# Rescheduling a three-hop graph kernel: early pipeline order on the engines, pad clearing, weight loads, and the exactness check divided between two engines

A Trainium2 kernel in raw Bass, reviewed for correctness before it was run.

## The reference

~~~python
import numpy as np
import jax
import jax.numpy as jnp
def _softmax(x, axis=-1):
    return jax.nn.softmax(x, axis=axis)
def _gelu(x):
    return jax.nn.gelu(x, approximate=True)
def _silu(x):
    return jax.nn.silu(x)
def _sigmoid(x):
    return jax.nn.sigmoid(x)
def _layernorm(x, axis=-1, eps=1e-05):
    m = jnp.mean(x, axis=axis, keepdims=True)
    v = jnp.var(x, axis=axis, keepdims=True)
    return (x - m) / jnp.sqrt(v + eps)
def _scatter_add(tgt, idx, src, axis=0):
    return tgt.at[idx].add(src)
def _segment_sum(src, seg, n):
    return jax.ops.segment_sum(src, seg, n)
kernel_name = 'mk_adj_resnorm_d1_adj_r2_8c29f2'
def setup_inputs(seed: int=0):
    np.random.seed(seed)
    _w = jnp.asarray
    def _rec_inputs():
        import jax
        import jax.numpy as jnp
        _gk = jax.random.key(seed)
        x = -0.000929 + 1 * jax.random.normal(jax.random.fold_in(_gk, 1), (1354, 128), jnp.float32)
        _a = jax.random.bernoulli(jax.random.fold_in(_gk, 2), 0.00295421, (1354, 1354))
        _af = _a.astype(jnp.float32)
        adj = _af
        return (x, adj)
    x, adj = _rec_inputs()
    def _L0_gnn_setup():
        import jax, jax.numpy as jnp
        import numpy as np
        N = 4096
        F_IN = 128
        FILTERS = 128
        EDGE_PROB = 0.004
        key = jax.random.key(seed)
        k_x, k_a, k_w1, k_w2, k_w3 = jax.random.split(key, 5)
        x = jax.random.normal(k_x, (N, F_IN), dtype=jnp.float32)
        A = (jax.random.uniform(k_a, (N, N)) < EDGE_PROB).astype(jnp.float32)
        scale = 1.0 / np.sqrt(F_IN)
        W1 = jax.random.normal(k_w1, (F_IN, FILTERS), dtype=jnp.float32) * scale
        W2 = jax.random.normal(k_w2, (F_IN, FILTERS), dtype=jnp.float32) * scale
        W3 = jax.random.normal(k_w3, (F_IN, FILTERS), dtype=jnp.float32) * scale
        return {'x': x, 'A': A, 'W1': W1, 'W2': W2, 'W3': W3}
    _L0_gnn_all = _L0_gnn_setup()
    _L0_gnn_in = {k: v for k, v in _L0_gnn_all.items() if k in ('W1', 'W2', 'W3')}
    del _L0_gnn_all
    return {'x': x, 'adj': adj, 'L0_gnn_W1': _L0_gnn_in['W1'], 'L0_gnn_W2': _L0_gnn_in['W2'], 'L0_gnn_W3': _L0_gnn_in['W3']}
def reference(x, adj, L0_gnn_W1, L0_gnn_W2, L0_gnn_W3):
    import jax
    import jax.numpy as jnp
    def _L0_gnn_ref(x, A, W1, W2, W3):
        import jax, jax.numpy as jnp
        import numpy as np
        N = 4096
        F_IN = 128
        FILTERS = 128
        EDGE_PROB = 0.004
        A2 = A @ A
        A3 = A2 @ A
        f1 = A @ x @ W1
        f2 = A2 @ x @ W2
        f3 = A3 @ x @ W3
        return (f1 + f2 + f3) / 3.0
    x = _layernorm(x + _L0_gnn_ref(x, adj, L0_gnn_W1, L0_gnn_W2, L0_gnn_W3), axis=-1)
    return x
_drawn_inputs = setup_inputs
def setup_inputs(seed=0):
    import zlib
    import numpy as np
    out = dict(_drawn_inputs(seed))
    spreads = {}
    factors = {}
    for name, (base, spread) in spreads.items():
        noise = np.random.default_rng([zlib.crc32(name.encode()), seed]).standard_normal(out[name].shape)
        drawn = base * np.exp(spread * noise) if base else spread * noise
        out[name] = jnp.asarray(drawn.astype(out[name].dtype))
    for name, factor in factors.items():
        out[name] = (out[name] * factor).astype(out[name].dtype)
    return out
~~~

## The kernel before

This version passed the check below.

~~~python
from contextlib import ExitStack
import concourse.bass as bass
from concourse import mybir
F32 = mybir.dt.float32
F32R = mybir.dt.float32r
BF16 = mybir.dt.bfloat16
U16 = mybir.dt.uint16
I32 = mybir.dt.int32
ALU = mybir.AluOpType
ACT = mybir.ActivationFunctionType
AX = mybir.AxisListType
P = 128
Q = 32
G = P // Q
EPS = 1e-5
LEAD = 2
WARM = 6
SLOTS = 4
def gnn_resnorm(nc: bass.Bass, x: bass.AP, adj: bass.AP, w1: bass.AP, w2: bass.AP, w3: bass.AP, out: bass.AP):
    N, F = x.shape
    T = -(-N // (G * Q))
    SPAN = T * Q
    TAIL = N - (G - 1) * SPAN
    TF = TAIL // Q
    REST = TAIL - TF * Q
    assert F == P and 0 < REST and TF < T
    with ExitStack() as ctx:
        def sb(name, shape, dt):
            return ctx.enter_context(nc.sbuf_tensor(name, shape, dt))
        def sem(name):
            return ctx.enter_context(nc.semaphore(name))
        a_nat = sb("a_nat", [P, T, G, SPAN], F32)
        NT = 2
        a_turned = sb("a_turned", [P, NT, T, P], F32)
        a_t = sb("a_t", [P, T, T, P], F32R)
        x_sb = sb("x_sb", [P, T, F], F32)
        x_t = sb("x_t", [P, T, 2, P], F32R)
        w_sb = sb("w_sb", [P, 3, F], F32)
        w_pair = sb("w_pair", [P, 3, 2, F], F32R)
        v_even = sb("v_even", [P, T, 2, F], F32R)
        v_odd = sb("v_odd", [P, T, 2, F], F32R)
        v = [v_even, v_odd, v_even]
        ident = sb("ident", [P, P], F32)
        ones = sb("ones", [P, 1], F32)
        warm = sb("warm", [P, 512], BF16)
        eps = sb("eps", [P, 1], F32)
        t0_sb = sb("t0_sb", [P, 2, 2, F], F32)
        u0_sb = sb("u0_sb", [P, 2, 2, F], F32)
        t_sb = sb("t_sb", [P, SLOTS, F], F32)
        u_sb = sb("u_sb", [P, SLOTS, F], F32)
        y_sb = sb("y_sb", [P, T, F], F32)
        stats = sb("stats", [P, T, 6], F32)
        moments = sb("moments", [P, T, 2], F32)
        std = sb("std", [P, T], F32)
        rstd = sb("rstd", [P, T], F32)
        shift = sb("shift", [P, T], F32)
        low_out = sb("low_out", [P, G * SPAN], BF16)
        low_sum = sb("low_sum", [P, T], F32)
        low_all = sb("low_all", [P, 1], F32)
        flag = sb("flag", [1, 1], I32)
        g_factor = [sb(f"g_factor{i}", [P, T, F], F32) for i in range(2)]
        g_xt = sb("g_xt", [P, 2, P], F32R)
        a_stage = a_turned[:, 0, :, :]
        a_rows = a_turned[:, 1, :, :].rearrange("p s m -> p (s m)")
        bank = [ctx.enter_context(nc.psum_tensor(f"bank{i}", [P, 512], F32)) for i in range(8)]
        xt_ps, v0_ps = bank[0:2], bank[2:4]
        XB = 4
        XG = [(a, min(a + XB, T)) for a in range(0, T, XB)]
        VG = [(a, min(a + 2, T)) for a in range(0, T, 2)]
        def bank_of(n):
            return 4 + n % 4 if n < T else (n - T) % 8
        last_user = {}
        previous = []
        for n in range(3 * T):
            previous.append(last_user.get(bank_of(n)))
            last_user[bank_of(n)] = n
        order = []
        AHEAD = 4
        begun = [0] * AHEAD
        for t in range(T):
            order.append((t, 0, T))
            i = t - (T - 1 - AHEAD)
            if 0 <= i < AHEAD:
                begun[i] = t - 1
                order.append((T + i, 0, begun[i]))
        order += [(T + i, begun[i], T - 1) for i in range(AHEAD)]
        order += [(T + i, T - 1, T) for i in range(AHEAD)]
        order += [(n, 0, T) for n in range(T + AHEAD, 2 * T)]
        order += [(2 * T + i, 0, T - 1) for i in range(2)]
        order += [(2 * T + i, T - 1, T) for i in range(2)]
        order += [(n, 0, T) for n in range(2 * T + 2, 3 * T)]
        early = {2 + 3 * k: k for k in range(LEAD)}
        checks = {T + 1 + (3 * k) // 2: k for k in range(T)}
        verdict = max(checks) + 1
        assert len(checks) == T and verdict + 2 < 3 * T and len(early) == LEAD and max(early) < len(VG)
        warm_ready, ident_ready, pads_ready, consts_ready = map(sem, ("warm_ready", "ident_ready", "pads_ready", "consts_ready"))
        x_in, w_in, w_high, w_ready = map(sem, ("x_in", "w_in", "w_high", "w_ready"))
        a_in = [sem(f"a_in{t}") for t in range(T)]
        xt_done, xt_high, xt_ready = map(sem, ("xt_done", "xt_high", "xt_ready"))
        v0_done, v0_part, v0_sum, v0_high, v0_ready = map(sem, ("v0_done", "v0_part", "v0_sum", "v0_high", "v0_ready"))
        at_turned, at_ready = map(sem, ("at_turned", "at_ready"))
        mm_done, part_ready, sum_ready, high_ready, low_ready = map(
            sem, ("mm_done", "part_ready", "sum_ready", "high_ready", "low_ready"))
        lowsum_ready, lowall_ready, flag_done, flag_ready = map(sem, ("lowsum_ready", "lowall_ready", "flag_done", "flag_ready"))
        stats_ready, mom_ready, std_ready, rstd_ready, shift_ready, y_ready, out_done = map(
            sem, ("stats_ready", "mom_ready", "std_ready", "rstd_ready", "shift_ready", "y_ready", "out_done"))
        g_rows, g_at, g_x, g_mm, g_part, g_sum = map(sem, ("g_rows", "g_at", "g_x", "g_mm", "g_part", "g_sum"))
        x_dmas = []
        for g in range(G):
            e = T if g < G - 1 else TF
            x_dmas.append((x_sb[g * Q:(g + 1) * Q, 0:e, :],
                           x[g * SPAN:g * SPAN + e * Q, :].rearrange("(t c) f -> c t f", c=Q)))
        x_dmas.append((x_sb[(G - 1) * Q:(G - 1) * Q + REST, TF, :], x[N - REST:N, :]))
        def a_dmas(t):
            got = []
            for g in range(G):
                w = SPAN if g < G - 1 else TAIL
                hs = G if t < TF else G - 1
                rows = bass.AP(tensor=adj.tensor, offset=adj.offset + t * Q * N + g * SPAN,
                               ap=[[N, Q], [SPAN * N, hs], [1, w]])
                got.append((a_nat[g * Q:(g + 1) * Q, t, 0:hs, 0:w], rows))
                if t == TF:
                    got.append((a_nat[g * Q:g * Q + REST, t, G - 1, 0:w],
                                adj[N - REST:N, g * SPAN:g * SPAN + w]))
            return got
        out_dmas = []
        for a, b in ((0, 5), (5, TF)):
            for g in range(G):
                out_dmas.append((b, out[g * SPAN + a * Q:g * SPAN + b * Q, :].rearrange("(t c) f -> c t f", c=Q),
                                 y_sb[g * Q:(g + 1) * Q, a:b, :]))
        out_dmas.append((TF + 1, out[N - REST:N, :], y_sb[(G - 1) * Q:(G - 1) * Q + REST, TF, :]))
        for t in range(TF, T):
            rows = bass.AP(tensor=out.tensor, offset=out.offset + t * Q * F, ap=[[SPAN * F, G - 1], [F, Q], [1, F]])
            out_dmas.append((t + 1, rows, y_sb[0:(G - 1) * Q, t, :]))
        block = ctx.enter_context(nc.Block())
        @block.sync
        def _(sp):
            for dst, src in x_dmas:
                if dst.shape[0] == REST:
                    sp.wait_ge(pads_ready, 1)
                sp.dma_start(dst, src).then_inc(x_in, 16)
            for t in range(T):
                for dst, src in a_dmas(t):
                    if dst.shape[0] == REST:
                        sp.wait_ge(pads_ready, 2)
                    sp.dma_start(dst, src).then_inc(a_in[t], 16)
            for need, dst, src in out_dmas:
                sp.wait_ge(y_ready, need)
                sp.dma_start(dst, src).then_inc(out_done, 16)
            sp.wait_ge(flag_ready, 1)
            general = sp.value_load(flag[0:1, 0:1], min_val=0, max_val=1)
            with sp.If(general > 0):
                sp.wait_ge(y_ready, 2 * T)
                for _, dst, src in out_dmas:
                    sp.dma_start(dst, src).then_inc(out_done, 16)
                sp.wait_ge(out_done, 32 * len(out_dmas))
            sp.wait_ge(out_done, 16 * len(out_dmas))
        @block.gpsimd
        def _(pool):
            for i, w in enumerate((w1, w2, w3)):
                pool.dma_start(w_sb[:, i, :], w).then_inc(w_in, 16)
            nc.gpsimd.memset(x_sb[(G - 1) * Q:, TF:, :], 0.0).then_inc(pads_ready, 1)
            pool.wait_ge(pads_ready, 1)
            nc.gpsimd.memset(a_nat[:, TF:, G - 1, :], 0.0).then_inc(pads_ready, 1)
            pool.wait_ge(pads_ready, 2)
            nc.gpsimd.memset(ident[:], 0.0).then_inc(ident_ready, 1)
            pool.wait_ge(ident_ready, 1)
            nc.gpsimd.affine_select(out=ident[:], in_=ident[:], compare_op=ALU.not_equal, fill=1.0, base=0,
                                    pattern=[[-1, P]], channel_multiplier=1).then_inc(ident_ready, 1)
            pool.wait_ge(ident_ready, 2)
            nc.gpsimd.memset(a_nat[(G - 1) * Q:, 0:TF, :, TAIL:], 0.0).then_inc(pads_ready, 1)
            pool.wait_ge(pads_ready, 3)
            nc.gpsimd.memset(a_nat[(G - 1) * Q:, TF:, 0:G - 1, TAIL:], 0.0).then_inc(pads_ready, 1)
            pool.wait_ge(pads_ready, 4)
            pool.wait_ge(w_high, 1)
            nc.gpsimd.tensor_tensor(w_pair[:, :, 1, :], w_sb[:, :, :], w_pair[:, :, 0, :].bitcast(F32),
                                    ALU.subtract).then_inc(w_ready, 1)
            for i, (a, b) in enumerate(VG):
                pool.wait_ge(v0_high, i + 1)
                nc.gpsimd.tensor_tensor(v[0][:, a:b, 1, :], u0_sb[:, i % 2, 0:b - a, :], v[0][:, a:b, 0, :].bitcast(F32),
                                        ALU.subtract).then_inc(v0_ready, 1)
            for n in range(2 * T):
                p, t = divmod(n, T)
                pool.wait_ge(high_ready, n + 1)
                nc.gpsimd.tensor_tensor(v[p + 1][:, t, 1, :], u_sb[:, n % SLOTS, :], v[p + 1][:, t, 0, :].bitcast(F32),
                                        ALU.subtract).then_inc(low_ready, 1)
        @block.scalar
        def _(act):
            def store_at(t):
                act.wait_ge(at_turned, t + 1)
                nc.scalar.activation(a_t[:, t, :, :], a_turned[:, t % NT, :, :], ACT.Copy).then_inc(at_ready, 1)
            def check_low(t):
                if t:
                    act.wait_ge(lowsum_ready, t)
                lows = a_nat[:, t, :, :].rearrange("p h j -> p (h j)").bitcast(U16)[:, 0:2 * G * SPAN:2]
                nc.scalar.activation(low_out[:, :], lows, ACT.Copy,
                                     accum_out=low_sum[:, t:t + 1]).then_inc(lowsum_ready, 1)
            act.wait_ge(consts_ready, 1)
            nc.scalar.activation(std[:, 0:1], eps[:, :], ACT.Sqrt)
            act.wait_ge(w_in, 48)
            nc.scalar.activation(w_pair[:, :, 0, :], w_sb[:, :, :], ACT.Copy).then_inc(w_high, 1)
            for i, (a, b) in enumerate(XG):
                act.wait_ge(xt_done, i + 1)
                nc.scalar.activation(x_t[:, a:b, 0, :], xt_ps[i % 2][:, 0:(b - a) * P].rearrange("p (t n) -> p t n", n=P),
                                     ACT.Copy).then_inc(xt_high, 1)
            for i, (a, b) in enumerate(VG):
                ps = v0_ps[i % 2][:, 0:(b - a) * 2 * F].rearrange("p (t h f) -> p t h f", h=2, f=F)
                act.wait_ge(v0_done, i + 1)
                if i >= 2:
                    act.wait_ge(v0_sum, i - 1)
                nc.scalar.activation(t0_sb[:, i % 2, 0:b - a, :], ps[:, :, 1, :], ACT.Copy).then_inc(v0_part, 1)
                act.wait_ge(v0_sum, i + 1)
                nc.scalar.activation(v[0][:, a:b, 0, :], u0_sb[:, i % 2, 0:b - a, :], ACT.Copy).then_inc(v0_high, 1)
                if i in early:
                    store_at(early[i])
            def part(n):
                act.wait_ge(mm_done, n + 1)
                if n >= SLOTS:
                    act.wait_ge(sum_ready, n - SLOTS + 1)
                nc.scalar.activation(t_sb[:, n % SLOTS, :], bank[bank_of(n)][:, F:2 * F], ACT.Copy).then_inc(part_ready, 1)
            def high(n):
                p, t = divmod(n, T)
                act.wait_ge(sum_ready, n + 1)
                if p == 1:
                    act.wait_ge(mm_done, T)
                nc.scalar.activation(v[p + 1][:, t, 0, :], u_sb[:, n % SLOTS, :], ACT.Copy).then_inc(high_ready, 1)
            for n in range(2 * T):
                if n + LEAD < T:
                    store_at(n + LEAD)
                part(n)
                high(n)
                if n in checks:
                    check_low(checks[n])
            def root(n):
                t = n % T
                act.wait_ge(mom_ready, n + 1)
                nc.scalar.activation(std[:, t:t + 1], moments[:, t, 1:2], ACT.Sqrt, bias=eps[:, :]).then_inc(std_ready, 1)
            def normalise(n):
                t = n % T
                act.wait_ge(shift_ready, n + 1)
                nc.scalar.activation(y_sb[:, t, :], y_sb[:, t, :], ACT.Identity, bias=shift[:, t:t + 1],
                                     scale=rstd[:, t:t + 1]).then_inc(y_ready, 1)
            for t in range(T):
                root(t)
                if 2 * T + t in checks:
                    check_low(checks[2 * T + t])
                if t >= 1:
                    normalise(t - 1)
            normalise(T - 1)
            act.wait_ge(flag_ready, 1)
            general = act.value_load(flag[0:1, 0:1], min_val=0, max_val=1)
            with act.If(general > 0):
                for t in range(T):
                    root(T + t)
                    normalise(T + t)
        @block.vector
        def _(dve):
            nc.vector.memset(warm[:], 0.0).then_inc(warm_ready, 1)
            nc.vector.memset(eps[:], EPS).then_inc(consts_ready, 1)
            nc.vector.memset(ones[:], 1.0).then_inc(consts_ready, 1)
            def turn_a(t):
                dve.wait_ge(a_in[t], 16 * len(a_dmas(t)))
                dve.wait_ge(pads_ready, 4)
                if t >= NT:
                    dve.wait_ge(at_ready, t - NT + 1)
                nc.vector.transpose(a_turned[:, t % NT, :, :].rearrange("p s (h r) -> p h s r", r=Q),
                                    a_nat[:, t, :, :].rearrange("p h (s c) -> p h s c", c=Q)).then_inc(at_turned, 1)
            for i, (a, b) in enumerate(XG):
                dve.wait_ge(xt_high, i + 1)
                nc.vector.tensor_tensor(x_t[:, a:b, 1, :], xt_ps[i % 2][:, 0:(b - a) * P].rearrange("p (t n) -> p t n", n=P),
                                        x_t[:, a:b, 0, :].bitcast(F32), ALU.subtract).then_inc(xt_ready, 1)
            for i, (a, b) in enumerate(VG):
                ps = v0_ps[i % 2][:, 0:(b - a) * 2 * F].rearrange("p (t h f) -> p t h f", h=2, f=F)
                dve.wait_ge(v0_part, i + 1)
                if i >= 2:
                    dve.wait_ge(v0_ready, i - 1)
                nc.vector.tensor_tensor(u0_sb[:, i % 2, 0:b - a, :], ps[:, :, 0, :], t0_sb[:, i % 2, 0:b - a, :],
                                        ALU.add).then_inc(v0_sum, 1)
                if i in early:
                    turn_a(early[i])
            def add_up(n):
                dve.wait_ge(part_ready, n + 1)
                if n >= SLOTS:
                    dve.wait_ge(low_ready, n - SLOTS + 1)
                nc.vector.tensor_tensor(u_sb[:, n % SLOTS, :], bank[bank_of(n)][:, 0:F], t_sb[:, n % SLOTS, :], ALU.add
                                        ).then_inc(sum_ready, 1)
            for n in range(2 * T):
                if n + LEAD < T:
                    turn_a(n + LEAD)
                add_up(n)
            def invert(n):
                t = n % T
                dve.wait_ge(std_ready, n + 1)
                nc.vector.reciprocal(rstd[:, t:t + 1], std[:, t:t + 1]).then_inc(rstd_ready, 1)
            def find_shift(n):
                t = n % T
                dve.wait_ge(rstd_ready, n + 1)
                nc.vector.scalar_tensor_tensor(shift[:, t:t + 1], moments[:, t, 0:1], -1.0, rstd[:, t:t + 1],
                                               ALU.mult, ALU.mult).then_inc(shift_ready, 1)
            for t in range(T):
                n = 2 * T + t
                ps = bank[bank_of(n)]
                dve.wait_ge(mm_done, n + 1)
                dve.wait_ge(sum_ready, n - SLOTS + 1)
                nc.vector.scalar_tensor_tensor(t_sb[:, n % SLOTS, :], ps[:, F:2 * F], 1.0 / 3.0, x_sb[:, t, :],
                                               ALU.mult, ALU.add).then_inc(part_ready, 1)
                if t >= 1:
                    invert(t - 1)
                dve.wait_ge(part_ready, n + 1)
                nc.vector.scalar_tensor_tensor(y_sb[:, t, :], ps[:, 0:F], 1.0 / 3.0, t_sb[:, n % SLOTS, :],
                                               ALU.mult, ALU.add).then_inc(sum_ready, 1)
                if t >= 1:
                    find_shift(t - 1)
                dve.wait_ge(sum_ready, n + 1)
                nc.vector.bn_stats(stats[:, t, :], y_sb[:, t, :]).then_inc(stats_ready, 1)
                dve.wait_ge(stats_ready, t + 1)
                nc.vector.bn_aggr(moments[:, t, :], stats[:, t, :]).then_inc(mom_ready, 1)
                if n == verdict:
                    dve.wait_ge(lowsum_ready, T)
                    nc.vector.tensor_reduce(low_all[:], low_sum[:], AX.X, ALU.add).then_inc(lowall_ready, 1)
                if n == verdict + 2:
                    dve.wait_ge(flag_done, 1)
                    nc.vector.tensor_scalar(flag[:], bank[bank_of(verdict + 1)][0:1, 511:512], 1.0, None, ALU.min
                                            ).then_inc(flag_ready, 1)
            invert(T - 1)
            find_shift(T - 1)
            general = dve.value_load(flag[0:1, 0:1], min_val=0, max_val=1)
            with dve.If(general > 0):
                dve.wait_ge(out_done, 16 * len(out_dmas))
                nc.vector.memset(low_all[:], 0.0).then_inc(g_sum, 1)
                for q in range(4):
                    with dve.Fori(0, T) as t:
                        m = q * T + t
                        if q < 3:
                            nc.vector.tensor_copy(g_xt[:, :, :], x_t[:, bass.ds(t, 1), :, :].rearrange(
                                "p o h n -> p (o h) n").bitcast(F32)).then_inc(g_x, 1)
                        if q >= 1:
                            nc.vector.tensor_copy(a_rows, a_nat[:, bass.ds(t, 1), :, :].rearrange("p o h j -> p (o h j)")
                                                  ).then_inc(g_rows, 1)
                            dve.wait_ge(g_rows, m - T + 1)
                            nc.vector.transpose(a_stage.rearrange("p s (h r) -> p h s r", r=Q),
                                                a_rows.rearrange("p (h s c) -> p h s c", h=G, c=Q)).then_inc(g_at, 1)
                        dve.wait_ge(g_mm, m + 1)
                        if q < 3:
                            nc.vector.tensor_copy(t_sb[:, 0, :], bank[0][:, F:2 * F]).then_inc(g_part, 1)
                            dve.wait_ge(g_part, m + 1)
                            nc.vector.tensor_tensor(g_factor[q % 2][:, bass.ds(t, 1), :].rearrange("p o f -> p (o f)"),
                                                    bank[0][:, 0:F], t_sb[:, 0, :], ALU.add).then_inc(g_sum, 1)
                        else:
                            nc.vector.scalar_tensor_tensor(y_sb[:, bass.ds(t, 1), :].rearrange("p o f -> p (o f)"),
                                                           bank[0][:, 0:F], 1.0 / 3.0,
                                                           x_sb[:, bass.ds(t, 1), :].rearrange("p o f -> p (o f)"),
                                                           ALU.mult, ALU.add).then_inc(g_sum, 1)
                dve.wait_ge(g_sum, 4 * T + 1)
                for t in range(T):
                    nc.vector.bn_stats(stats[:, t, :], y_sb[:, t, :]).then_inc(stats_ready, 1)
                    dve.wait_ge(stats_ready, T + t + 1)
                    nc.vector.bn_aggr(moments[:, t, :], stats[:, t, :]).then_inc(mom_ready, 1)
                    invert(T + t)
                    find_shift(T + t)
        @block.tensor
        def _(pe):
            pe.wait_ge(warm_ready, 1)
            for i in range(WARM):
                nc.tensor.matmul(bank[4 + i % 4][:, :], warm[:, 0:P], warm[:, :], start=True, stop=True)
            pe.wait_ge(ident_ready, 2)
            pe.wait_ge(pads_ready, 1)
            pe.wait_ge(x_in, 16 * len(x_dmas))
            def transpose_x(i):
                a, b = XG[i]
                if i >= 2:
                    pe.wait_ge(xt_ready, i - 1)
                for k in range(a, b):
                    mm = nc.tensor.transpose(xt_ps[i % 2][:, (k - a) * P:(k - a + 1) * P], x_sb[:, k, :], ident[:])
                mm.then_inc(xt_done, 1)
            def times_w(ps, t, w, stop):
                nc.tensor.matmul(ps, x_t[:, t, 0, :], w_pair[:, w, :, :].rearrange("p h f -> p (h f)"), start=True, stop=False)
                return nc.tensor.matmul(ps, x_t[:, t, 1, :], w_pair[:, w, :, :].rearrange("p h f -> p (h f)"),
                                        start=False, stop=stop)
            transpose_x(0)
            transpose_x(1)
            pe.wait_ge(w_ready, 1)
            for i, (a, b) in enumerate(VG):
                if i == 1:
                    transpose_x(2)
                pe.wait_ge(xt_ready, (b - 1) // XB + 1)
                if i >= 2:
                    pe.wait_ge(v0_sum, i - 1)
                for t in range(a, b):
                    mm = times_w(v0_ps[i % 2][:, (t - a) * 2 * F:(t - a + 1) * 2 * F], t, 2, True)
                mm.then_inc(v0_done, 1)
            factor_waits = [0] * 3
            for n, s0, s1 in order:
                p, t = divmod(n, T)
                ps = bank[bank_of(n)][:, 0:2 * F]
                if s0 == 0:
                    if previous[n] is not None:
                        pe.wait_ge(sum_ready, previous[n] + 1)
                    elif n >= T:
                        pe.wait_ge(v0_sum, len(VG))
                    if p < 2:
                        times_w(ps, t, 1 - p, False)
                if p == 0:
                    pe.wait_ge(at_ready, t + 1)
                for s in range(s0, s1):
                    if s >= factor_waits[p]:
                        factor_waits[p] = s + 1
                        if p == 0:
                            pe.wait_ge(v0_ready, s // 2 + 1)
                        else:
                            pe.wait_ge(low_ready, (p - 1) * T + s + 1)
                    mm = nc.tensor.matmul(ps, a_t[:, t, s, :], v[p][:, s, :, :].rearrange("p h f -> p (h f)"),
                                          start=(p == 2 and s == 0), stop=(s == T - 1))
                if s1 == T:
                    mm.then_inc(mm_done, 1)
                if n == verdict + 2:
                    pe.wait_ge(consts_ready, 2)
                    pe.wait_ge(lowall_ready, 1)
                    pe.wait_ge(sum_ready, verdict + 2)
                    nc.tensor.matmul(bank[bank_of(verdict + 1)][0:1, 511:512], low_all[:], ones[:],
                                     start=True, stop=True).then_inc(flag_done, 1)
            pe.wait_ge(flag_ready, 1)
            general = pe.value_load(flag[0:1, 0:1], min_val=0, max_val=1)
            with pe.If(general > 0):
                ps = bank[0]
                for q in range(4):
                    pe.wait_ge(g_sum, q * T + 1)
                    with pe.Fori(0, T) as t:
                        m = q * T + t
                        pe.wait_ge(g_sum, m + 1)
                        if q < 3:
                            pe.wait_ge(g_x, m + 1)
                            for h in range(2):
                                mm = nc.tensor.matmul(ps[:, 0:2 * F], g_xt[:, h, :],
                                                      w_pair[:, 2 - q, :, :].rearrange("p h f -> p (h f)"),
                                                      start=(h == 0), stop=(q == 0 and h == 1))
                        if q >= 1:
                            pe.wait_ge(g_at, m - T + 1)
                            for s in range(T):
                                mm = nc.tensor.matmul(ps[:, 0:F], a_stage[:, s, :], g_factor[(q - 1) % 2][:, s, :],
                                                      start=(q == 3 and s == 0), stop=(s == T - 1))
                        mm.then_inc(g_mm, 1)
_INS = ["x", "adj", "L0_gnn_W1", "L0_gnn_W2", "L0_gnn_W3"]
def kernel(**inputs):
    import numpy as _np
    import concourse.bacc as _bacc
    from concourse import mybir as _mybir
    from concourse.bass_utils import run_bass_kernel_spmd as _run
    nc = _bacc.Bacc("TRN2", target_bir_lowering=False, num_devices=1)
    arrays, args = {}, []
    for name in _INS:
        a = _np.ascontiguousarray(inputs[name])
        arrays[f"in_{name}_dram"] = a
        args.append(nc.dram_tensor(f"in_{name}_dram", a.shape, _mybir.dt.from_np(a.dtype), kind="ExternalInput").ap())
    shape = inputs["x"].shape
    args.append(nc.dram_tensor("out_0_dram", shape, _mybir.dt.float32, kind="ExternalOutput").ap())
    gnn_resnorm(nc, *args)
    r = _run(nc, [arrays], core_ids=[0])
    return r.results[0]["out_0_dram"]
~~~

## The change

The change shortens the kernel's start and evens the load across engines. Weight loads move to the ScalarE queue, and two pad memsets move from GpSimd to VectorE. ScalarE takes the next partial sum before it rounds the current one, and the two early adjacency transposes are issued one step earlier relative to the sums. The test that every adjacency entry has zero low bits is divided into six ScalarE sums and five VectorE maxima, so the verdict comes two output tiles sooner.

~~~diff
--- before.py
+++ after.py
@@ -88,21 +88,24 @@
         order += [(n, 0, T) for n in range(T + AHEAD, 2 * T)]
         order += [(2 * T + i, 0, T - 1) for i in range(2)]
         order += [(2 * T + i, T - 1, T) for i in range(2)]
         order += [(n, 0, T) for n in range(2 * T + 2, 3 * T)]
-        early = {2 + 3 * k: k for k in range(LEAD)}
-        checks = {T + 1 + (3 * k) // 2: k for k in range(T)}
-        verdict = max(checks) + 1
-        assert len(checks) == T and verdict + 2 < 3 * T and len(early) == LEAD and max(early) < len(VG)
-        warm_ready, ident_ready, pads_ready, consts_ready = map(sem, ("warm_ready", "ident_ready", "pads_ready", "consts_ready"))
+        early = {1: 0, 4: 1}
+        early_store = {2: 0, 5: 1}
+        act_checks = dict(zip((T + 1, T + 3, T + 5, T + 7, 2 * T, 2 * T + 2), range(0, T, 2)))
+        dve_checks = dict(zip((T, T + 2, T + 4, T + 6, T + 8), range(1, T, 2)))
+        verdict = 2 * T + 4
+        assert len(act_checks) + len(dve_checks) == T and len(early) == LEAD and max(early) < len(VG)
+        warm_ready, ident_ready, pads_ready, columns_ready, consts_ready = map(
+            sem, ("warm_ready", "ident_ready", "pads_ready", "columns_ready", "consts_ready"))
         x_in, w_in, w_high, w_ready = map(sem, ("x_in", "w_in", "w_high", "w_ready"))
         a_in = [sem(f"a_in{t}") for t in range(T)]
         xt_done, xt_high, xt_ready = map(sem, ("xt_done", "xt_high", "xt_ready"))
         v0_done, v0_part, v0_sum, v0_high, v0_ready = map(sem, ("v0_done", "v0_part", "v0_sum", "v0_high", "v0_ready"))
         at_turned, at_ready = map(sem, ("at_turned", "at_ready"))
         mm_done, part_ready, sum_ready, high_ready, low_ready = map(
             sem, ("mm_done", "part_ready", "sum_ready", "high_ready", "low_ready"))
-        lowsum_ready, lowall_ready, flag_done, flag_ready = map(sem, ("lowsum_ready", "lowall_ready", "flag_done", "flag_ready"))
+        lowsum_act, lowsum_dve, lowall_ready, flag_done, flag_ready = map(sem, ("lowsum_act", "lowsum_dve", "lowall_ready", "flag_done", "flag_ready"))
         stats_ready, mom_ready, std_ready, rstd_ready, shift_ready, y_ready, out_done = map(
             sem, ("stats_ready", "mom_ready", "std_ready", "rstd_ready", "shift_ready", "y_ready", "out_done"))
         g_rows, g_at, g_x, g_mm, g_part, g_sum = map(sem, ("g_rows", "g_at", "g_x", "g_mm", "g_part", "g_sum"))
         x_dmas = []
@@ -131,8 +134,10 @@
         out_dmas.append((TF + 1, out[N - REST:N, :], y_sb[(G - 1) * Q:(G - 1) * Q + REST, TF, :]))
         for t in range(TF, T):
             rows = bass.AP(tensor=out.tensor, offset=out.offset + t * Q * F, ap=[[SPAN * F, G - 1], [F, Q], [1, F]])
             out_dmas.append((t + 1, rows, y_sb[0:(G - 1) * Q, t, :]))
+        def low_words(t):
+            return a_nat[:, t, :, :].rearrange("p h j -> p (h j)").bitcast(U16)[:, 0:2 * G * SPAN:2]
         block = ctx.enter_context(nc.Block())
         @block.sync
         def _(sp):
             for dst, src in x_dmas:
@@ -156,23 +161,17 @@
                 sp.wait_ge(out_done, 32 * len(out_dmas))
             sp.wait_ge(out_done, 16 * len(out_dmas))
         @block.gpsimd
         def _(pool):
-            for i, w in enumerate((w1, w2, w3)):
-                pool.dma_start(w_sb[:, i, :], w).then_inc(w_in, 16)
             nc.gpsimd.memset(x_sb[(G - 1) * Q:, TF:, :], 0.0).then_inc(pads_ready, 1)
             pool.wait_ge(pads_ready, 1)
-            nc.gpsimd.memset(a_nat[:, TF:, G - 1, :], 0.0).then_inc(pads_ready, 1)
-            pool.wait_ge(pads_ready, 2)
             nc.gpsimd.memset(ident[:], 0.0).then_inc(ident_ready, 1)
             pool.wait_ge(ident_ready, 1)
             nc.gpsimd.affine_select(out=ident[:], in_=ident[:], compare_op=ALU.not_equal, fill=1.0, base=0,
                                     pattern=[[-1, P]], channel_multiplier=1).then_inc(ident_ready, 1)
             pool.wait_ge(ident_ready, 2)
-            nc.gpsimd.memset(a_nat[(G - 1) * Q:, 0:TF, :, TAIL:], 0.0).then_inc(pads_ready, 1)
-            pool.wait_ge(pads_ready, 3)
-            nc.gpsimd.memset(a_nat[(G - 1) * Q:, TF:, 0:G - 1, TAIL:], 0.0).then_inc(pads_ready, 1)
-            pool.wait_ge(pads_ready, 4)
+            nc.gpsimd.memset(a_nat[:, TF:, G - 1, :], 0.0).then_inc(pads_ready, 1)
+            pool.wait_ge(pads_ready, 2)
             pool.wait_ge(w_high, 1)
             nc.gpsimd.tensor_tensor(w_pair[:, :, 1, :], w_sb[:, :, :], w_pair[:, :, 0, :].bitcast(F32),
                                     ALU.subtract).then_inc(w_ready, 1)
             for i, (a, b) in enumerate(VG):
@@ -185,35 +184,44 @@
                 nc.gpsimd.tensor_tensor(v[p + 1][:, t, 1, :], u_sb[:, n % SLOTS, :], v[p + 1][:, t, 0, :].bitcast(F32),
                                         ALU.subtract).then_inc(low_ready, 1)
         @block.scalar
         def _(act):
+            for i, w in ((2, w3), (1, w2), (0, w1)):
+                act.dma_start(w_sb[:, i, :], w).then_inc(w_in, 16)
             def store_at(t):
                 act.wait_ge(at_turned, t + 1)
                 nc.scalar.activation(a_t[:, t, :, :], a_turned[:, t % NT, :, :], ACT.Copy).then_inc(at_ready, 1)
             def check_low(t):
                 if t:
-                    act.wait_ge(lowsum_ready, t)
-                lows = a_nat[:, t, :, :].rearrange("p h j -> p (h j)").bitcast(U16)[:, 0:2 * G * SPAN:2]
-                nc.scalar.activation(low_out[:, :], lows, ACT.Copy,
-                                     accum_out=low_sum[:, t:t + 1]).then_inc(lowsum_ready, 1)
+                    act.wait_ge(lowsum_act, t // 2)
+                nc.scalar.activation(low_out[:, :], low_words(t), ACT.Copy,
+                                     accum_out=low_sum[:, t:t + 1]).then_inc(lowsum_act, 1)
             act.wait_ge(consts_ready, 1)
             nc.scalar.activation(std[:, 0:1], eps[:, :], ACT.Sqrt)
             act.wait_ge(w_in, 48)
             nc.scalar.activation(w_pair[:, :, 0, :], w_sb[:, :, :], ACT.Copy).then_inc(w_high, 1)
             for i, (a, b) in enumerate(XG):
                 act.wait_ge(xt_done, i + 1)
                 nc.scalar.activation(x_t[:, a:b, 0, :], xt_ps[i % 2][:, 0:(b - a) * P].rearrange("p (t n) -> p t n", n=P),
                                      ACT.Copy).then_inc(xt_high, 1)
-            for i, (a, b) in enumerate(VG):
+            def part0(i):
+                a, b = VG[i]
                 ps = v0_ps[i % 2][:, 0:(b - a) * 2 * F].rearrange("p (t h f) -> p t h f", h=2, f=F)
                 act.wait_ge(v0_done, i + 1)
                 if i >= 2:
                     act.wait_ge(v0_sum, i - 1)
                 nc.scalar.activation(t0_sb[:, i % 2, 0:b - a, :], ps[:, :, 1, :], ACT.Copy).then_inc(v0_part, 1)
+            def high0(i):
+                a, b = VG[i]
                 act.wait_ge(v0_sum, i + 1)
                 nc.scalar.activation(v[0][:, a:b, 0, :], u0_sb[:, i % 2, 0:b - a, :], ACT.Copy).then_inc(v0_high, 1)
-                if i in early:
-                    store_at(early[i])
+            part0(0)
+            for i in range(len(VG)):
+                if i + 1 < len(VG):
+                    part0(i + 1)
+                high0(i)
+                if i in early_store:
+                    store_at(early_store[i])
             def part(n):
                 act.wait_ge(mm_done, n + 1)
                 if n >= SLOTS:
                     act.wait_ge(sum_ready, n - SLOTS + 1)
@@ -224,14 +232,14 @@
                 if p == 1:
                     act.wait_ge(mm_done, T)
                 nc.scalar.activation(v[p + 1][:, t, 0, :], u_sb[:, n % SLOTS, :], ACT.Copy).then_inc(high_ready, 1)
             for n in range(2 * T):
+                part(n)
+                if n in act_checks:
+                    check_low(act_checks[n])
+                high(n)
                 if n + LEAD < T:
                     store_at(n + LEAD)
-                part(n)
-                high(n)
-                if n in checks:
-                    check_low(checks[n])
             def root(n):
                 t = n % T
                 act.wait_ge(mom_ready, n + 1)
                 nc.scalar.activation(std[:, t:t + 1], moments[:, t, 1:2], ACT.Sqrt, bias=eps[:, :]).then_inc(std_ready, 1)
@@ -241,10 +249,10 @@
                 nc.scalar.activation(y_sb[:, t, :], y_sb[:, t, :], ACT.Identity, bias=shift[:, t:t + 1],
                                      scale=rstd[:, t:t + 1]).then_inc(y_ready, 1)
             for t in range(T):
                 root(t)
-                if 2 * T + t in checks:
-                    check_low(checks[2 * T + t])
+                if 2 * T + t in act_checks:
+                    check_low(act_checks[2 * T + t])
                 if t >= 1:
                     normalise(t - 1)
             normalise(T - 1)
             act.wait_ge(flag_ready, 1)
@@ -257,11 +265,14 @@
         def _(dve):
             nc.vector.memset(warm[:], 0.0).then_inc(warm_ready, 1)
             nc.vector.memset(eps[:], EPS).then_inc(consts_ready, 1)
             nc.vector.memset(ones[:], 1.0).then_inc(consts_ready, 1)
+            nc.vector.memset(a_nat[(G - 1) * Q:, 0:TF, :, TAIL:], 0.0).then_inc(columns_ready, 1)
+            nc.vector.memset(a_nat[(G - 1) * Q:, TF:, 0:G - 1, TAIL:], 0.0).then_inc(columns_ready, 1)
             def turn_a(t):
                 dve.wait_ge(a_in[t], 16 * len(a_dmas(t)))
-                dve.wait_ge(pads_ready, 4)
+                dve.wait_ge(pads_ready, 2)
+                dve.wait_ge(columns_ready, 2)
                 if t >= NT:
                     dve.wait_ge(at_ready, t - NT + 1)
                 nc.vector.transpose(a_turned[:, t % NT, :, :].rearrange("p s (h r) -> p h s r", r=Q),
                                     a_nat[:, t, :, :].rearrange("p h (s c) -> p h s c", c=Q)).then_inc(at_turned, 1)
@@ -284,11 +295,16 @@
                     dve.wait_ge(low_ready, n - SLOTS + 1)
                 nc.vector.tensor_tensor(u_sb[:, n % SLOTS, :], bank[bank_of(n)][:, 0:F], t_sb[:, n % SLOTS, :], ALU.add
                                         ).then_inc(sum_ready, 1)
             for n in range(2 * T):
-                if n + LEAD < T:
-                    turn_a(n + LEAD)
+                if n + LEAD < T and n == 0:
+                    turn_a(LEAD)
                 add_up(n)
+                if n + LEAD + 1 < T:
+                    turn_a(n + LEAD + 1)
+                if n in dve_checks:
+                    t = dve_checks[n]
+                    nc.vector.tensor_reduce(low_sum[:, t:t + 1], low_words(t), AX.X, ALU.max).then_inc(lowsum_dve, 1)
             def invert(n):
                 t = n % T
                 dve.wait_ge(std_ready, n + 1)
                 nc.vector.reciprocal(rstd[:, t:t + 1], std[:, t:t + 1]).then_inc(rstd_ready, 1)
@@ -315,9 +331,10 @@
                 nc.vector.bn_stats(stats[:, t, :], y_sb[:, t, :]).then_inc(stats_ready, 1)
                 dve.wait_ge(stats_ready, t + 1)
                 nc.vector.bn_aggr(moments[:, t, :], stats[:, t, :]).then_inc(mom_ready, 1)
                 if n == verdict:
-                    dve.wait_ge(lowsum_ready, T)
+                    dve.wait_ge(lowsum_act, len(act_checks))
+                    dve.wait_ge(lowsum_dve, len(dve_checks))
                     nc.vector.tensor_reduce(low_all[:], low_sum[:], AX.X, ALU.add).then_inc(lowall_ready, 1)
                 if n == verdict + 2:
                     dve.wait_ge(flag_done, 1)
                     nc.vector.tensor_scalar(flag[:], bank[bank_of(verdict + 1)][0:1, 511:512], 1.0, None, ALU.min
~~~

## The check

The check is the build for the chip, then a run in the instruction-level simulator with its race detector on. The run must end, and the outputs must be finite and agree with the reference within bounds. The ways it can end:

A. it passes
B. a data race: two accesses to the same memory (SBUF, PSUM or DRAM) that nothing orders, a PSUM bank conflict among them
C. a semaphore race: a wait that different increments can meet, or an increment or clear that is not ordered with a wait and can change what the wait sees
D. deadlock or hang: instructions wait on each other for ever, whether the build finds the cycle, the simulator stops, or the run times out
E. NaN or inf turns up in an output or on the way
F. wrong values: finite, but they differ from the reference by more than the check allows
G. a read of memory that was never written or still holds another tile's data, or an access out of bounds
H. the build refuses the kernel: no space, an operand or instruction that the hardware rules do not allow, or a check of the builder such as low-precision accumulation
I. the chip stops the program with an error

## The review, before the run

Sizes: N=1354 gives T=11, SPAN=352, TAIL=298, TF=9, REST=10. `XG` has 3 groups and `VG` has 6.

**Start-up order, the likeliest deadlock.** ScalarE now runs part0(0), part0(1), high0(0), part0(2), high0(1), and so on.
- `part0(i+1)` needs `v0_done` i+2 and `v0_sum` i. Both lead back to VectorE's add i-1.
- That add waits for `v0_ready` i-2, which comes from high0(i-3). ScalarE has already issued it, so there is no cycle.
- `t0_sb[i % 2]` is rewritten only after `v0_sum` i-1, when add i-2 has read it. The same wait on TensorE protects `v0_ps[i % 2]`.
- ScalarE reading group i+1 and VectorE reading group i use different banks.
- `store_at(0)` follows high0(2) and needs turn_a(0), which follows add 1. `store_at(1)` follows high0(5) and needs turn_a(1), which follows add 4. Neither turn needs a later ScalarE step.

**Main loop.**
- VectorE turns tile 2 before add_up(0), then tile n+3 after add_up(n) for n=0..7. Tiles 0 to 10 are each turned once, in order.
- turn_a(n+3) waits for `at_ready` n+2, which is store_at(n+1). ScalarE issues that after high(n-1), before part(n).
- store_at(n+2) follows high(n) and needs turn_a(n+2), issued one VectorE iteration earlier.
- TensorE tile t needs store_at(t), which depends only on tiles up to t-2.
- The interleaved pass-1 entries such as (11, 0, 5) need `low_ready` 5, hence high(4), with tiles 0 to 6 already multiplied. This is safe.

**Pads.**
- Pool's second `pads_ready` increment is still `a_nat[:, TF:, G - 1, :]`, the memset that SP's 10-row loads wait for. Moving `ident` ahead of it does not renumber the counts.
- The VectorE memsets cover partitions 96 and up, columns 298 and up: all h for t<9, and h<3 for t≥9. They touch neither Pool's h=3 region nor the loads, which stop at column 298 on those partitions.
- The old Pool memsets were equally unordered with the interleaved loads, so exact disjointness already sufficed.
- `turn_a` waits for both `pads_ready` 2 and `columns_ready` 2. ScalarE inherits that order through `at_turned`.

**Weights.** Three ScalarE DMAs give 48, and ScalarE waits for 48 before writing `w_pair`. Pool reads `w_sb` after `w_high`. There is no cast, so the hardware queue is legal.

**Low-word check.**
- ScalarE steps 12, 14, 16, 18, 22, 24 cover tiles 0, 2, 4, 6, 8, 10. VectorE steps 11, 13, 15, 17, 19 cover 1, 3, 5, 7, 9. All 11 columns of `low_sum` are written, and the two engines' columns are disjoint.
- `act.wait_ge(lowsum_act, t // 2)` asks for 1 to 5, which serialises `low_out`.
- Each VectorE reduction reads a tile whose `a_in` that engine already waited for.
- The reduction takes strided uint16 into one fp32 value per partition with `max`, so there is no low-precision accumulation. The adjacency holds 0.0 and 1.0, whose low halves are zero, so the flag is 0.

**Verdict.**
- verdict=26. VectorE waits for counts 6 and 5. ScalarE's last check follows root(2), which needs `mom_ready` 3, already given at n=24. Nothing circles back.
- TensorE's flag product after n=28 waits for `lowall_ready` and `sum_ready` 28, then writes column 511 of bank_of(27)=0.
- Tile 27 is that bank's last user, and both VectorE reads of it precede `sum_ready` 28. Tiles 29 to 32 use banks 2 to 5, so VectorE's flag read meets no writer.
- VectorE waits for `flag_done` only after its own work for n=28, so the two engines do not block each other.

The least trusted place is the new uint16 `tensor_reduce`, for builder acceptance. Next is the unordered but disjoint pair of pad memsets on Pool and VectorE. The arithmetic that reaches the output is unchanged.

A 90%, B 3%, C 1%, D 2%, E 0.5%, F 1%, G 0.5%, H 1.5%, I 0.5%.
Forecast: A

## The result

The version passed the check.

## Why

The result says only that the build, the run, the race detector and the comparison went through. The reasons below come from reading the code. No run with a part left out is shown, so each slip below is not run.

**Start-up lookahead.** ScalarE issues `part0(i + 1)` ahead of `high0(i)`.
- part0(i+1) needs the VectorE add for group i-1. That add waits for `v0_ready` i-2, which traces back to high0(i-3), issued earlier on ScalarE. No wait points forward.
- `u0_sb` has two slots. Add i+2 overwrites the slot that high0(i) reads, and `dve.wait_ge(v0_ready, i - 1)` holds it back. In that add the wait asks for i+1, so Pool has finished group i, and Pool starts a group only after `v0_high`.
- Dropping that wait would let VectorE write a slot that Pool still reads; ScalarE issues high0(i) ahead of part0(i+2), whose `v0_part` add i+2 waits for.

**Adjacency turns.** After add_up(n), VectorE issues `turn_a(n + LEAD + 1)`, which is tile n+3. In this loop that is the order of turns and sums VectorE had before; what moved is ScalarE's store_at(n+2), from before part(n) to after high(n).
- With NT=2 its wait is `at_ready` n+2, given by store_at(n+1). For n of 1 and up ScalarE issues that store after high(n-1), which needs only add_up(n-1), already behind; for n=0 it is the early store after high0(5).
- Suppose turn_a(n+4) were placed before add_up(n). In code order, VectorE would have the turn and then add_up(n); ScalarE would have high(n) and then store_at(n+2). The turn waits for that store, high(n) waits for add_up(n), and add_up(n) sits behind the turn: a deadlock.

**Pad counts.** Pool now raises `pads_ready` twice instead of four times.
- SP's waits for 1 and 2 still mean the same two memsets, because `a_nat[:, TF:, G - 1, :]` stays second.
- `turn_a` asks for `pads_ready` 2 and `columns_ready` 2. Leaving the old `dve.wait_ge(pads_ready, 4)` would have hung VectorE.
- The moved memsets cover partitions from 96 and columns from 298. The loads there end at column 298, and Pool's region is h=3 for tiles from 9 on, so the moved memsets share no byte with either.

**Divided check.** ScalarE takes tiles 0, 2, 4, 6, 8, 10 and VectorE takes 1, 3, 5, 7, 9, each into its own column of `low_sum`.
- `act.wait_ge(lowsum_act, t // 2)` asks for 1 to 5, one for each earlier ScalarE check. Keeping `t` would ask for 2 at the second check, when only one increment exists, and ScalarE would stop.
- The final reduction waits for 6 and 5. The second wait orders VectorE's reads against its own earlier writes. By the Trainium skill's VectorE page, back-to-back operations on that engine do not by themselves make a dependent read safe.
- A maximum and a sum of non-negative words are zero in the same cases, so mixing them keeps the flag's meaning.

**Verdict.** verdict=26, so the flag product follows tile 28 and lands in column 511 of bank 0.
- Tile 27 is that bank's last user, and `pe.wait_ge(sum_ready, verdict + 2)` asks for 28, so both VectorE reads of it are done.
- Tiles 22 and 23 each appear twice in `order`. A verdict of 20 or 21 would put the flag product in TensorE's stream twice, and VectorE's last loop, which starts at n=22, would never meet `n == verdict`, so TensorE would stop at its wait for `lowall_ready`; tile 28 appears once.

**Not settled.** Entries of 0.0 and 1.0 have zero low halves, so the flag is 0 and the guarded general branch was not run. A nonzero low word on the VectorE side was not run either. Nothing shown measures a speed gain.

## On a chip

The simulator pass does not show the chip's timing or whether the new order is faster. The skill's PSUM page says two engines touching one bank and quadrant at once raise an error on the chip; by the code's waits the ScalarE and VectorE reads fall in different banks or in sequence, but no chip run is shown. Nothing shown tests the strided uint16 reduction or the general branch on hardware.

## The review in hindsight

The forecast was right. The deciding step was counting waits against increments in each reordered place: "turn_a(n+3) waits for `at_ready` n+2, which is store_at(n+1)", then placing that store before part(n) on ScalarE. The same counting settled 1 to 5 for `lowsum_act`, and 6 and 5 at the verdict.

There are two gaps. For the lookahead the review followed `t0_sb` and `v0_ps` but not `u0_sb`, which ScalarE and Pool still read while VectorE runs ahead. The line that closes it is `dve.wait_ge(v0_ready, i - 1)`, with Pool's `pool.wait_ge(v0_high, i + 1)` behind it.

The review also found that the flag is 0 without adding that the general branch would therefore go unexercised, so the pass says nothing about what that branch computes.

The place it trusted least, the uint16 `tensor_reduce`, was accepted by the build.

## What to carry to other kernels

When work moves between engines or one step earlier, recount every semaphore it touched: increments that remain, the event each number now stands for, and each wait that used the old total. For a deeper lookahead, list each rotating buffer and find the wait that frees its slot, then check that nothing the freeing step depends on, through any engine, comes after the waiter in the waiter's engine order. When a reduction is divided between engines, wait on each engine's count, the reading engine's own included.
